# A change to a kernel

A Trainium2 kernel in raw Bass. Each change is traced through the code before it is run; then its result is given, and at the end why.

## The inputs

From the reference program:

~~~python
kernel_name = 'mk_xattn_ffn_d2_seqx_r8_913b9a'
~~~

The reference program's inputs, by name, type and shape:

~~~text
x: float32 [2, 256, 128]
ctx_1024: float32 [2, 512, 128]
mask_SxS2_ik0: int32 [256, 512]
L0_xattn_w_q: float32 [128, 128]
L0_xattn_b_q: float32 [128]
L0_xattn_w_k: float32 [128, 128]
L0_xattn_b_k: float32 [128]
L0_xattn_w_v: float32 [128, 128]
L0_xattn_b_v: float32 [128]
L0_xattn_w_out: float32 [128, 128]
L0_xattn_b_out: float32 [128]
L0_ffn_gate_w: float32 [16, 128]
L0_ffn_gate_bias: float32 [16]
L0_ffn_w1: float32 [16, 96, 128]
L0_ffn_w2: float32 [16, 128, 96]
L0_ffn_w3: float32 [16, 96, 128]
L0_ffn_ws1: float32 [96, 128]
L0_ffn_ws2: float32 [128, 96]
L0_ffn_ws3: float32 [96, 128]
L1_xattn_Wq: float32 [128, 128]
L1_xattn_bq: float32 [128]
L1_xattn_Wk: float32 [128, 128]
L1_xattn_bk: float32 [128]
L1_xattn_Wv: float32 [128, 128]
L1_xattn_bv: float32 [128]
L1_xattn_Wo: float32 [128, 128]
L1_xattn_bo: float32 [128]
L1_xattn_ln_g: float32 [128]
L1_xattn_ln_b: float32 [128]
L1_ffn_gate_w: float32 [128, 8]
L1_ffn_w1: float32 [8, 128, 256]
L1_ffn_b1: float32 [8, 256]
L1_ffn_ln1_g: float32 [8, 256]
L1_ffn_ln1_b: float32 [8, 256]
L1_ffn_w2: float32 [8, 256, 128]
L1_ffn_b2: float32 [8, 128]
L1_ffn_ln_g: float32 [128]
L1_ffn_ln_b: float32 [128]
~~~

## The kernel

This version passes the check below. Parts that the changes do not touch are left out, as marked.

~~~python
from contextlib import ExitStack
import numpy as np
import concourse.bass as bass
from concourse import mybir
F32, BF16, I32 = mybir.dt.float32, mybir.dt.bfloat16, mybir.dt.int32
ALU = mybir.AluOpType
ACT = mybir.ActivationFunctionType
AX = mybir.AxisListType
B, S, S2, D = 2, 256, 512, 128
H, DK = 16, 8
QT, KT = S // 128, S2 // 128
PARTS = 3
STACK = PARTS * PARTS * DK
MAX_ROW = 96
ROWS_K = MAX_ROW + PARTS
MG = 2
E0, I0 = 16, 96
T0 = E0 * I0 // 128
E1, H1 = 8, 256
GROUPS0 = 4
HG = 4
NG = H // HG
VW = 32
SCALE = float(DK) ** -0.5
EPS = 1e-5
MASKED = -float(2.0 ** 100)
LOWEST = -3.0e38
LAG = 5
PV_LAG = LAG + HG
HEADS = B * H
ROW_NAMES = ["bv0", "bo0", "bv1", "bo1", "lnf_g", "lnf_b"]
COL_BK0, COL_BQ0, COL_BK1, COL_BQ1, COL_LNG, COL_LNB, COL_G1 = 0, 1, 2, 3, 4, 5, 6
COL_B1 = COL_G1 + 2 * E1
NCOLS = COL_B1 + 2 * E1
def attention_ffn_kernel(nc, x, ctxT, mask, maskT, attn_w, cols, rows, gate_bias, ties, ident,
                         gate0, gate1, wg0, wu0, wd0, wsd0, select0, wu1, bu1, wd1, bd1, out):
    ctx = ExitStack()
    with ctx:
        def sb(name, shape, dt=F32):
            return ctx.enter_context(nc.sbuf_tensor(name, shape, dt))
        def sem(name):
            return ctx.enter_context(nc.semaphore(name))
        k_bounce = [nc.dram_tensor(f"k_bounce{i}", [PARTS, 128, S2], BF16, kind="Internal").ap()
                    for i in range(4)]
        q_bounce = [nc.dram_tensor(f"q_bounce{i}", [PARTS, PARTS, 128, S], BF16, kind="Internal").ap()
                    for i in range(4)]
        x_sb = sb("x_sb", [128, B, QT, D])
        ctxT_sb = sb("ctxT_sb", [128, B, S2])
        probs = sb("probs", [128, 2 * HG, KT * S])
        mask_q = probs[:, 0, :].bitcast(I32).rearrange("p (t k) -> p t k", t=QT)
        mask_k = probs[:, 1, :].bitcast(I32).rearrange("p (t q) -> p t q", t=KT)
# ... lines 52 to 55 left out
        W_K, W_Q, W_V, W_O = 0, 1, 2, 3
# ... lines 57 to 100 left out
        o_sb = sb("o_sb", [128, 2, S])
        rden = sb("rden", [128, QT, HG])
        att = [[sb(f"att{b}", [128, QT, D]) for b in range(B)],
               [shared_area[:, b * S:(b + 1) * S].rearrange("p (t d) -> p t d", t=QT) for b in range(B)]]
# ... lines 105 to 135 left out
        def late(at, size, pattern, **kw):
            return early[:, at:at + size].rearrange(pattern, **kw)
# ... lines 138 to 147 left out
        bank = ctx.enter_context(nc.psum_tensor("bank", [128, 8, 512], F32))
        MISC, OUT = 7, 6
# ... lines 150 to 215 left out
        def _(pe):
            mm = pe.matmul
            def misc(name):
                if use:
                    pe.wait_ge(misc_free, len(use))
                use[name] = len(use) + 1
            def k_projection(i):
                l, b = divmod(i, B)
                pe.wait_ge(ld[f"ctx{b}"], 16)
                pe.wait_ge(ld[f"aw{l}"], 16)
                mm(bank[:, i, :], aw[:, l, W_K, :], ctxT_sb[:, b, :], start=True, stop=True).then_inc(k_proj, 1)
            def v_projection(i, at):
                l, b = divmod(i, B)
                pe.wait_ge(ld[f"ctx{b}"], 16)
                pe.wait_ge(ld[f"aw{l}"], 16)
                for t in range(KT):
                    last = mm(bank[:, at, t * D:(t + 1) * D], ctxT_sb[:, b, t * 128:(t + 1) * 128],
                              aw[:, l, W_V, :], start=True, stop=True)
                last.then_inc(v_proj, 1)
            def transpose_tokens(n, b):
                pe.wait_ge(normed[n], QT * (b + 1))
                misc(f"xT_{n}{b}")
                for t in range(QT):
                    last = pe.transpose(bank[:, MISC, t * 128:(t + 1) * 128], norm[n][b][:, t, :], idf[:, :])
                last.then_inc(misc_ready, 1)
            def q_projection(l, b):
                n = ("a0", "a1n")[l]
                pe.wait_ge(xT_ready[n], b + 1)
                misc(f"q{l}{b}")
                mm(bank[:, MISC, 0:S], aw[:, l, W_Q, :], xT[n][b][:, :], start=True, stop=True).then_inc(misc_ready, 1)
            def score_rows(n, qt):
                l, b, h = n // HEADS, n % HEADS // H, n % H
                if n == 0 and qt == 0:
                    pe.wait_ge(first_stacked, 16 * (PARTS + 1))
                    pe.wait_ge(k_evacuated, 2)
                if h == (HG if n < H else 0) and qt == 0:
                    pe.wait_ge(k_stacked[l * B + b], 16 * PARTS)
                    pe.wait_ge(q_stacked[l * B + b], 16)
                if n >= 1:
                    pe.wait_ge(max_done, 2 * (n - 1) + qt + 1)
                mm(bank[:, qt, :], q_stack[0:STACK, b, h, qt * 128:(qt + 1) * 128],
                   k_stack[0:STACK, b, h, :], start=True, stop=True).then_inc(for_max, 1)
            def max_transpose(g):
                pe.wait_ge(max_parts, g + 1)
                if g == 0:
                    pe.wait_ge(consts_ready, 1)
                misc(f"max{g}")
                o = bank[MAX_ROW:ROWS_K, MISC, 0:MG * S // 2].bitcast(BF16)
                for j in range(MG):
                    for t in range(QT):
                        at = j * S + t * 128
                        last = pe.transpose(o[:, at:at + 128], max_part[:, g % 2, j, t, :], idb[:, :])
                last.then_inc(misc_ready, 1)
            def score_cols(n, kts):
                l, b, h = n // HEADS, n % HEADS // H, n % H
                if kts[0] == 0:
                    if n % MG == 0:
                        pe.wait_ge(max_copied, n // MG + 1)
                    if n == 0:
                        pe.wait_ge(ld["pad"], 16 * 3)
                        pe.wait_ge(k_evacuated, 4)
                        pe.wait_ge(mask_ready, 2)
                        pe.wait_ge(v_ready, 2)
                    if n == 1:
                        pe.wait_ge(v_ready, 3)
                    if n == HEADS:
                        pe.wait_ge(hid0_ready, B * (T0 // 2 + 1))
                    if n >= 2:
                        pe.wait_ge(exp_done, n - 1)
                at = 2 + 2 * (n % 2)
                for kt in kts:
                    o = bank[:, at + kt // 2, kt % 2 * S:(kt % 2 + 1) * S]
                    last = mm(o, k_stack[:, b, h, kt * 128:(kt + 1) * 128], q_stack[:, b, h, :],
                              start=True, stop=(l == 1))
                    if l == 0:
                        last = mm(o, idb[:, :], bias_k[:, kt, :], start=False, stop=True)
                if kts[-1] == KT - 1:
                    last.then_inc(scores_ready, 1)
            def values(g, kt):
                l, b = g // (B * NG), g % (B * NG) // NG
                if kt == 0:
                    pe.wait_ge(exp_done, HG * (g + 1))
                    pe.wait_ge(v_ready, 2 * B)
                    if g >= 1:
                        pe.wait_ge(o_copied, g)
                    if g == B * NG:
                        pe.wait_ge(res_ready[2], QT * B)
                for j in range(HG):
                    h = g % NG * HG + j
                    last = mm(bank[VW * j:VW * (j + 1), OUT, 0:S], v_ext[l][:, b * KT + kt, h * (DK + 1):h * (DK + 1) + VW],
                              probs[:, (g * HG + j) % (2 * HG), kt * S:(kt + 1) * S],
                              start=(kt == 0), stop=(kt == KT - 1))
                if kt == KT - 1:
                    last.then_inc(pv_done, 1)
            def o_transpose(g):
                pe.wait_ge(o_copied, g + 1)
                misc(f"o{g}")
                for t in range(QT):
                    last = pe.transpose(bank[:, MISC, t * 128:(t + 1) * 128], o_sb[:, g % 2, t * 128:(t + 1) * 128], idf[:, :])
                last.then_inc(misc_ready, 1)
            def att_transpose(l, b):
                pe.wait_ge(att_done, NG * (l * B + b + 1))
                misc(f"attT{l}{b}")
                for t in range(QT):
                    last = pe.transpose(bank[:, MISC, t * 128:(t + 1) * 128], att[l][b][:, t, :], idf[:, :])
                last.then_inc(misc_ready, 1)
            def out_projection(l, b):
                pe.wait_ge(attT_done, l * B + b + 1)
                misc(f"out{l}{b}")
                for t in range(QT):
                    last = mm(bank[:, MISC, t * D:(t + 1) * D], attT[l][b][:, t * 128:(t + 1) * 128], aw[:, l, W_O, :],
                              start=True, stop=True)
                last.then_inc(misc_ready, 1)
            def gate_logits(l, b):
                n, e, w = (("f0", E0, g0_sb), ("f1", E1, g1_sb))[l]
                pe.wait_ge(xT_ready[n], b + 1)
                pe.wait_ge(ld["router"], 16 * 4)
                misc(f"gate{l}{b}")
                for t in range(QT):
                    last = mm(bank[:, MISC, t * e:(t + 1) * e], xT[n][b][:, t * 128:(t + 1) * 128], w[:, :],
                              start=True, stop=True)
                last.then_inc(misc_ready, 1)
            def combine_transpose(l, b):
                pe.wait_ge(combined[l], b + 1)
                misc(f"c{l}{b}")
                for t in range(QT):
                    if l == 0:
                        o = bank[0:PARTS * E0, MISC, 0:128].bitcast(BF16)
                        last = pe.transpose(o[:, t * 128:(t + 1) * 128], c_part[:, t].rearrange("p a e -> p (a e)"), idb[:, :])
                    else:
                        last = pe.transpose(bank[0:E1, MISC, t * 128:(t + 1) * 128], combine[1][b][:, t, :], idf[:, :])
                last.then_inc(misc_ready, 1)
            def bias_down1(b):
                pe.wait_ge(c_ready[1], b + 1)
                misc(f"b2{b}")
                for t in range(QT):
                    last = mm(bank[:, MISC, t * D:(t + 1) * D], cT1[b][:, t * 128:(t + 1) * 128], bd1_sb[:, :],
                              start=True, stop=True)
                last.then_inc(misc_ready, 1)
            def up0(b, i):
                u = b * (T0 // 2 + 1) + i
                at = 2 + 2 * (u % 2)
                if i == 0 and b == 0:
                    pe.wait_ge(exp_done, HEADS)
                    pe.wait_ge(ld["wg0"], 16)
                    pe.wait_ge(ld["wu0"], 16)
                if i == 0:
                    pe.wait_ge(sel_ready, 1)
                    pe.wait_ge(c_ready[0], b + 1)
                shared = i == T0 // 2
                m = I0 if shared else 128
                if not shared:
                    misc(f"spread{u}")
                    for j in range(2):
                        last = mm(bank[:, MISC, j * S:(j + 1) * S], sel[:, 2 * i + j, :], c_rows[b][:, :], start=True, stop=True)
                    last.then_inc(misc_ready, 1)
                if u >= 2:
                    pe.wait_ge(hid0_ready, u - 1)
                for j in range(1 if shared else 2):
                    t = 2 * i + j
                    mm(bank[0:m, at + j, 0:S], wg0_sb[:, t * 128:t * 128 + m], xT["f0"][b][:, :], start=True, stop=True)
                    last = mm(bank[0:m, at + j, S:2 * S], wu0_sb[:, t * 128:t * 128 + m], xT["f0"][b][:, :], start=True, stop=True)
                last.then_inc(gu_ready, 1)
            def down0(b, i):
                u = b * (T0 // 2 + 1) + i
                shared = i == T0 // 2
                pe.wait_ge(hid0_ready, u + 1)
                if u == 0:
                    pe.wait_ge(o_copied, B * NG)
                    pe.wait_ge(ld["wd0"], 32)
                if b == 1 and i == 0:
                    pe.wait_ge(res_ready[2], QT)
                m = I0 if shared else 128
                for j in range(1 if shared else 2):
                    w = wsd0_sb[:, :] if shared else wd0_sb[:, 2 * i + j, :]
                    for t in range(QT):
                        last = mm(bank[:, OUT, t * D:(t + 1) * D], hid0[0:m, u % 2, j, t * 128:(t + 1) * 128], w,
                                  start=(i == 0 and j == 0 and t == 0), stop=shared, skip_group_check=True)
                last.then_inc(down0_done, 1)
            def up1(b, i):
                w = b * (E1 // 2) + i
                if w == 0:
                    pe.wait_ge(max_done, 4 * HEADS)
                    pe.wait_ge(exp_done, 2 * HEADS)
                    pe.wait_ge(ld["wu1"], 16)
                    pe.wait_ge(bu1_ready, 16 * PARTS)
                    pe.wait_ge(ones_ready, 1)
                if w >= 2:
                    pe.wait_ge(norm1_done, 4 * (w - 1))
                for t in range(QT):
                    o = bank[:, 2 * (w % 2) + t, :]
                    mm(o, xT["f1"][b][:, t * 128:(t + 1) * 128],
                       wu1_sb[:, 2 * i:2 * i + 2, :].rearrange("p e n -> p (e n)"), start=True, stop=False)
                    last = mm(o, ones_parts[:, 0:128], bu1_rows[:, 2 * i * H1:(2 * i + 2) * H1], start=False, stop=True)
                last.then_inc(up1_ready, 1)
            def transpose1(b, i):
                w = b * (E1 // 2) + i
                pe.wait_ge(norm1_done, 4 * (w + 1))
                if w >= 1:
                    pe.wait_ge(gelu_done, 4 * w)
                for e in range(2):
                    for half in range(2):
                        for t in range(QT):
                            at = half * S + t * 128
                            last = pe.transpose(bank[:, 4 + e, at:at + 128],
                                                hn1[:, w % 2, t, e, half * 128:(half + 1) * 128], idf[:, :])
                        last.then_inc(tr1_ready, 1)
            def down1(b, i):
                w = b * (E1 // 2) + i
                pe.wait_ge(gelu_done, 4 * (w + 1))
                if w == 0:
                    pe.wait_ge(o_copied, 2 * B * NG)
                    pe.wait_ge(ld["wd1"], 32)
                if w >= 1:
                    pe.wait_ge(acc_done, 4 * w)
                for e in range(2):
                    for t in range(QT):
                        for half in range(2):
                            last = mm(bank[:, OUT, (e * QT + t) * D:(e * QT + t + 1) * D],
                                      hid1[:, w % 2, 2 * e + half, t * 128:(t + 1) * 128],
                                      wd1_sb[:, 2 * (2 * i + e) + half, :], start=(half == 0), stop=(half == 1))
                last.then_inc(down1_done, 1)
            def attention(l, extra):
                for s in range(HEADS + PV_LAG):
                    n, m = l * HEADS + s, l * HEADS + s - LAG
                    if s < HEADS:
                        score_rows(n, 0)
                    if 0 <= s - LAG < HEADS:
                        score_cols(m, range(0, KT // 2))
                    if s < HEADS:
                        score_rows(n, 1)
                    if s % MG == 1 and 0 <= (s - 3) // MG < HEADS // MG:
                        max_transpose(l * HEADS // MG + (s - 3) // MG)
                    if 0 <= s - LAG < HEADS:
                        score_cols(m, range(KT // 2, KT))
                    if s % HG == PV_LAG % HG and s >= PV_LAG + HG:
                        o_transpose(l * B * NG + (s - PV_LAG) // HG - 1)
                    if s >= PV_LAG:
                        values(l * B * NG + (s - PV_LAG) // HG, (s - PV_LAG) % HG)
                    for f in extra.get(s, []):
                        f()
            k_projection(0)
            pe.wait_ge(ld["ident"], 16)
            transpose_tokens("a0", 0)
            q_projection(0, 0)
            k_projection(1)
            transpose_tokens("a0", 1)
            v_projection(0, 4)
            q_projection(0, 1)
            v_projection(1, 5)
            v_projection(2, OUT)
            k_projection(2)
            k_projection(3)
            pe.wait_ge(k_evacuated, 4)
            v_projection(3, 3)
            attention(0, {
                26: [lambda: att_transpose(0, 0)],
                27: [lambda: out_projection(0, 0)],
                31: [lambda: transpose_tokens("f0", 0)],
                32: [lambda: gate_logits(0, 0)],
                40: [lambda: combine_transpose(0, 0)],
            })
            def experts0(b, extra):
                for i in range(T0 // 2 + 1):
                    up0(b, i)
                    for f in extra.get(i, []):
                        f()
                    if i >= 1:
                        down0(b, i - 1)
                    for f in extra.get(i + 0.5, []):
                        f()
                down0(b, T0 // 2)
            experts0(0, {
                0: [lambda: o_transpose(B * NG - 1)],
                1: [lambda: att_transpose(0, 1)],
                1.5: [lambda: out_projection(0, 1)],
                2.5: [lambda: transpose_tokens("f0", 1)],
                3: [lambda: gate_logits(0, 1)],
                6.5: [lambda: combine_transpose(0, 1)],
            })
            experts0(1, {
                2: [lambda: transpose_tokens("a1n", 0)],
                3: [lambda: q_projection(1, 0)],
            })
            attention(1, {
                2: [lambda: transpose_tokens("a1n", 1)],
                4: [lambda: q_projection(1, 1)],
                26: [lambda: att_transpose(1, 0)],
                27: [lambda: out_projection(1, 0)],
                31: [lambda: transpose_tokens("f1", 0)],
                32: [lambda: gate_logits(1, 0)],
                36: [lambda: combine_transpose(1, 0)],
                38: [lambda: bias_down1(0)],
            })
            steps = [(b, i) for b in range(B) for i in range(E1 // 2)]
            tail = {0: [lambda: o_transpose(2 * B * NG - 1), lambda: att_transpose(1, 1)],
                    1: [lambda: out_projection(1, 1)],
                    2: [lambda: transpose_tokens("f1", 1), lambda: gate_logits(1, 1)],
                    3: [lambda: combine_transpose(1, 1), lambda: bias_down1(1)]}
            for k in range(len(steps) + 2):
                if k < len(steps):
                    up1(*steps[k])
                if 1 <= k <= len(steps):
                    transpose1(*steps[k - 1])
                if k >= 2:
                    down1(*steps[k - 2])
                for f in tail.get(k, []):
                    f()
        @block.vector
        def _(dve):
            steps = [0]
            def then(ins):
                steps[0] += 1
                ins.then_inc(dve_step, 1)
                dve.wait_ge(dve_step, steps[0])
            def noted(ins):
                steps[0] += 1
                ins.then_inc(dve_step, 1)
            tt, ts, copy = dve.tensor_tensor, dve.tensor_scalar, dve.tensor_copy
            def norm_stats(n, b, src):
                for t in range(QT):
                    (then if t == QT - 1 else noted)(dve.bn_stats(stats[:, t, :], src[:, t, :]))
                for t in range(QT):
                    dve.bn_aggr(mean_var[n, b][:, t, :], stats[:, t, :]).then_inc(var_ready[n], 1)
            def normalise(n, b, src):
                dve.wait_ge(rstd_ready[n], b + 1)
                for t in range(QT):
                    ins = ts(norm[n][b][:, t, :], src[:, t, :], mean_var[n, b][:, t, 0:1], rstd[n, b][:, t:t + 1],
                             ALU.subtract, ALU.mult)
                    if n in normed:
                        ins.then_inc(normed[n], 1)
                    else:
                        (then if t == QT - 1 else noted)(ins)
            def xT_copy(n, b):
                dve.wait_ge(misc_ready, use[f"xT_{n}{b}"])
                if n == "a1n":
                    then(ts(xT[n][b][:, :], bank[:, MISC, 0:S], col[:, COL_LNG:COL_LNG + 1],
                            col[:, COL_LNB:COL_LNB + 1], ALU.mult, ALU.add))
                else:
                    then(copy(xT[n][b][:, :], bank[:, MISC, 0:S]))
                dve.sem_inc(xT_ready[n], 1)
                dve.sem_inc(misc_free, 1)
            def q_split(l, b):
                i = l * B + b
                c = (COL_BQ0, COL_BQ1)[l]
                if l == 1:
                    dve.wait_ge(q_written[b], 16 * PARTS)
                dve.wait_ge(misc_ready, use[f"q{l}{b}"])
                then(ts(q_part[b][:, 0, :], bank[:, MISC, 0:S], col[:, c:c + 1], None, ALU.add))
                then(dve.scalar_tensor_tensor(out=q_rest[:, :], in0=bank[:, MISC, 0:S], scalar=col[:, c:c + 1],
                                              in1=q_part[b][:, 0, :], op0=ALU.add, op1=ALU.subtract))
                dve.sem_inc(misc_free, 1)
                then(copy(q_part[b][:, 1, :], q_rest[:, :]))
                tt(q_part[b][:, 2, :], q_rest[:, :], q_part[b][:, 1, :], ALU.subtract).then_inc(q_parts[i], 1)
            def v_copy(i, at):
                l, b = divmod(i, B)
                dve.wait_ge(v_proj, i + 1)
                dve.wait_ge(v_zeroed[l], 2)
                dve.wait_ge(ld["row"], 16)
                if i == 3:
                    dve.wait_ge(k_evacuated, 4)
                src = bank[:, at, :].rearrange("p (t h d) -> p t h d", t=KT, h=H)
                bias = row[:, ROW_NAMES.index(f"bv{l}"), :].rearrange("p (h d) -> p h d", h=H)
                for t in range(KT):
                    ins = tt(v_heads[l][:, b * KT + t, :, 0:DK], src[:, t], bias, ALU.add)
                    (then if t == KT - 1 else noted)(ins)
                dve.sem_inc(v_ready, 1)
            def head_max(n, qt):
                dve.wait_ge(for_max, 2 * n + qt + 1)
                g = n // MG
                if g >= 2 and n % MG == 0 and qt == 0:
                    dve.wait_ge(max_parts, g - 1)
                o = row_max[:, g % 2, n % MG, qt:qt + 1]
                if 2 * n + qt >= 2:
                    dve.wait_ge(max_done, 2 * n + qt - 1)
                if n < HEADS:
                    ins = dve.tensor_tensor_reduce(discard[:, qt, :], bank[:, qt, :], bias_q[:, qt, :], 1.0, LOWEST,
                                                   ALU.add, ALU.max, o)
                else:
                    ins = dve.tensor_reduce(o, bank[:, qt, :], AX.X, ALU.max)
                ins.then_inc(max_done, 1)
            def divide(g):
                l, b = g // (B * NG), g % (B * NG) // NG
                dve.wait_ge(misc_ready, use[f"o{g}"])
                src = bank[:, MISC, 0:S].rearrange("p (t j v) -> p t j v", t=QT, j=HG)
                then(dve.reciprocal(rden[:, :, :], src[:, :, :, DK]))
                o = att[l][b][:, :, g % NG * HG * DK:(g % NG + 1) * HG * DK].rearrange("p t (j d) -> p t j d", j=HG)
                then(tt(o, src[:, :, :, 0:DK], rden[:, :, :].unsqueeze(3).to_broadcast([128, QT, HG, DK]), ALU.mult))
                dve.sem_inc(att_done, 1)
                dve.sem_inc(misc_free, 1)
            def attT_copy(l, b):
                dve.wait_ge(misc_ready, use[f"attT{l}{b}"])
                then(copy(attT[l][b][:, :], bank[:, MISC, 0:S]))
                dve.sem_inc(attT_done, 1)
                dve.sem_inc(misc_free, 1)
            def add_attention(l, b):
                s = 2 * l
                dve.wait_ge(misc_ready, use[f"out{l}{b}"])
                dve.wait_ge(res_bias_ready[s], b + 1)
                r = res[s + 1][b]
                then(tt(r, bank[:, MISC, 0:S].rearrange("p (t d) -> p t d", t=QT), res_bias[s][b][:, :, :], ALU.add))
                dve.sem_inc(misc_free, 1)
                if s + 1 == 3:
                    dve.sem_inc(res_ready[3], 1)
                norm_stats(("f0", "f1")[l], b, r)
# ... lines 621 to 633 left out
            def route0(b, part):
                v = r_biased[:, :, :].rearrange("p t (g k) -> p t g k", g=GROUPS0)
                c = combine[0][b]
                if part == 0:
                    dve.wait_ge(gate_exp[0], b + 1)
                    dve.wait_ge(ld["router"], 16 * 4)
                    then(ts(r_exp[:, :, :], r_exp[:, :, :], 1.0, None, ALU.add))
                    then(dve.reciprocal(r_score[:, :, :], r_exp[:, :, :]))
                    for t in range(QT):
                        ins = tt(r_biased[:, t, :], r_score[:, t, :], gbias[:, :], ALU.add)
                        (then if t == QT - 1 else noted)(ins)
                    for i, (op, lo) in enumerate(((ALU.max, 0), (ALU.min, 0), (ALU.max, 2), (ALU.min, 2))):
                        ins = tt(r_pair[:, i], v[:, :, :, lo], v[:, :, :, lo + 1], op)
                        (then if i == 3 else noted)(ins)
                    noted(tt(r_top[:, 0], r_pair[:, 0], r_pair[:, 2], ALU.max))
                    noted(tt(r_top[:, 1], r_pair[:, 0], r_pair[:, 2], ALU.min))
                    then(tt(r_top[:, 2], r_pair[:, 1], r_pair[:, 3], ALU.max))
                    then(tt(r_top[:, 1], r_top[:, 1], r_top[:, 2], ALU.max))
                    then(tt(r_gsum[:, :, :], r_top[:, 0], r_top[:, 1], ALU.add))
                elif part == 1:
                    ranks(r_gsum[:, :, :], GROUPS0, r_ge, r_gt)
                    noted(ts(r_keep[:, :, :], r_rank[:, :, 0:GROUPS0], 2.0, None, ALU.is_lt))
                    then(ts(r_drop[:, :, :], r_rank[:, :, 0:GROUPS0], 2.0, LOWEST, ALU.is_ge, ALU.mult))
                    for t in range(QT):
                        keep = r_keep[:, t, :].unsqueeze(2).to_broadcast([128, GROUPS0, E0 // GROUPS0])
                        ins = tt(v[:, t], v[:, t], keep, ALU.mult)
                        (then if t == QT - 1 else noted)(ins)
                    for t in range(QT):
                        drop = r_drop[:, t, :].unsqueeze(2).to_broadcast([128, GROUPS0, E0 // GROUPS0])
                        ins = tt(v[:, t], v[:, t], drop, ALU.add)
                        (then if t == QT - 1 else noted)(ins)
                elif part == 2:
                    ranks(r_biased[:, :, :], E0, r_ge, r_gt)
                else:
                    then(dve.scalar_tensor_tensor(out=c[:, :, :], in0=r_rank[:, :, :], scalar=4.0, in1=r_score[:, :, :],
                                                  op0=ALU.is_lt, op1=ALU.mult))
                    then(dve.tensor_reduce(r_small[:, 0, :], c[:, :, :], AX.X, ALU.add))
                    then(ts(r_small[:, 0, :], r_small[:, 0, :], 1e-20, None, ALU.add))
                    then(dve.reciprocal(r_small[:, 1, :], r_small[:, 0, :]))
                    for t in range(QT):
                        ins = ts(c[:, t, :], c[:, t, :], r_small[:, 1, t:t + 1], 2.5, ALU.mult, ALU.mult)
                        (then if t == QT - 1 else noted)(ins)
                    then(copy(c_part[:, :, 0, :], c[:, :, :]))
                    then(tt(c_rest[:, :, :], c[:, :, :], c_part[:, :, 0, :], ALU.subtract))
                    then(copy(c_part[:, :, 1, :], c_rest[:, :, :]))
                    tt(c_part[:, :, 2, :], c_rest[:, :, :], c_part[:, :, 1, :], ALU.subtract).then_inc(combined[0], 1)
            def c_copy(l, b):
                dve.wait_ge(misc_ready, use[f"c{l}{b}"])
                if l == 0:
                    then(copy(c_rows[b][:, :], bank[0:PARTS * E0, MISC, 0:128].bitcast(BF16)))
                else:
                    then(copy(cT1[b][:, :], bank[0:E1, MISC, 0:S]))
                dve.sem_inc(c_ready[l], 1)
                dve.sem_inc(misc_free, 1)
            def gate_shift1(b):
                dve.wait_ge(misc_ready, use[f"gate1{b}"])
                src = bank[:, MISC, 0:QT * E1].rearrange("p (t e) -> p t e", t=QT)
                then(dve.tensor_reduce(r_small[:, 0, :], src, AX.X, ALU.max))
                then(tt(r_score[:, :, 0:E1], src, r_small[:, 0, :].unsqueeze(2).to_broadcast([128, QT, E1]), ALU.subtract))
                dve.sem_inc(misc_free, 1)
                dve.sem_inc(gate_in, 1)
            def route1(b):
                dve.wait_ge(gate_exp[1], b + 1)
                e = r_exp[:, :, 0:E1]
                then(dve.tensor_reduce(r_small[:, 0, :], e, AX.X, ALU.add))
                then(dve.reciprocal(r_small[:, 1, :], r_small[:, 0, :]))
                then(tt(r_score[:, :, 0:E1], e, r_small[:, 1, :].unsqueeze(2).to_broadcast([128, QT, E1]), ALU.mult))
                ranks(r_score[:, :, 0:E1], E1, r_ge, r_gt)
                c = combine[1][b]
                then(dve.scalar_tensor_tensor(out=c[:, :, :], in0=r_rank[:, :, 0:E1], scalar=2.0, in1=r_score[:, :, 0:E1],
                                              op0=ALU.is_lt, op1=ALU.mult))
                then(dve.tensor_reduce(r_small[:, 0, :], c[:, :, :], AX.X, ALU.add))
                then(dve.reciprocal(r_small[:, 1, :], r_small[:, 0, :]))
                tt(c[:, :, :], c[:, :, :], r_small[:, 1, :].unsqueeze(2).to_broadcast([128, QT, E1]), ALU.mult)\
                    .then_inc(combined[1], 1)
            def hidden0(b, i):
                u = b * (T0 // 2 + 1) + i
                at = 2 + 2 * (u % 2)
                dve.wait_ge(silu_done, u + 1)
                if u >= 2:
                    dve.wait_ge(down0_done, u - 1)
                if i == T0 // 2:
                    tt(hid0[0:I0, u % 2, 0, :], silu_g[0:I0, u % 2, 0, :], bank[0:I0, at, S:2 * S], ALU.mult)\
                        .then_inc(hid0_ready, 1)
                    return
                then(tt(gated[:, u % 2], silu_g[:, u % 2], bank[:, at:at + 2, S:2 * S], ALU.mult))
                dve.wait_ge(c_spread, b * (T0 // 2) + i + 1)
                tt(hid0[:, u % 2], gated[:, u % 2], c_sb[:, u % 2], ALU.mult).then_inc(hid0_ready, 1)
            def add_experts0(b):
                dve.wait_ge(down0_done, (b + 1) * (T0 // 2 + 1))
                for t in range(QT):
                    ins = tt(res[2][b][:, t, :], bank[:, OUT, t * D:(t + 1) * D], res[1][b][:, t, :], ALU.add)
                    ins.then_inc(res_ready[2], 1)
                dve.wait_ge(res_ready[2], QT * (b + 1))
                norm_stats("a1", b, res[2][b])
            def norm_twice(b):
                normalise("a1", b, res[2][b])
                norm_stats("a1n", b, norm["a1"][b])
                normalise("a1n", b, norm["a1"][b])
            def stats1(b, i):
                w = b * (E1 // 2) + i
                dve.wait_ge(up1_ready, w + 1)
                if w >= 2:
                    dve.wait_ge(rstd1_ready, w - 1)
                for t in range(QT):
                    for e in range(2):
                        k = 2 * t + e
                        ins = dve.bn_stats(st1[:, k, :], bank[:, 2 * (w % 2) + t, e * H1:(e + 1) * H1])
                        (then if k == 3 else noted)(ins)
                for k in range(4):
                    dve.bn_aggr(mv1[:, w % 2, k, :], st1[:, k, :]).then_inc(var1_ready, 1)
            def normalise1(b, i):
                w = b * (E1 // 2) + i
                dve.wait_ge(rstd1_ready, w + 1)
                if w >= 2:
                    dve.wait_ge(tr1_ready, 4 * (w - 1))
                for t in range(QT):
                    for e in range(2):
                        k = 2 * t + e
                        ts(hn1[:, w % 2, t, e, :], bank[:, 2 * (w % 2) + t, e * H1:(e + 1) * H1],
                           mv1[:, w % 2, k, 0:1], rs1[:, w % 2, k:k + 1], ALU.subtract, ALU.mult).then_inc(norm1_done, 1)
            def start_acc(b):
                dve.wait_ge(misc_ready, use[f"b2{b}"])
                then(tt(acc[b][:, :, :], bank[:, MISC, 0:S].rearrange("p (t d) -> p t d", t=QT), norm["f1"][b][:, :, :], ALU.add))
                dve.sem_inc(misc_free, 1)
            def accumulate1(b, i):
                w = b * (E1 // 2) + i
                dve.wait_ge(down1_done, w + 1)
                for e in range(2):
                    if e == 1:
                        dve.wait_ge(acc_done, 4 * w + QT)
                    elif i >= 1:
                        dve.wait_ge(acc_done, 4 * w)
                    for t in range(QT):
                        at = (e * QT + t) * D
                        dve.scalar_tensor_tensor(out=acc[b][:, t, :], in0=bank[:, OUT, at:at + D],
                                                 scalar=combine[1][b][:, t, 2 * i + e:2 * i + e + 1], in1=acc[b][:, t, :],
                                                 op0=ALU.mult, op1=ALU.add).then_inc(acc_done, 1)
            def last_stats(b):
                dve.wait_ge(acc_done, 4 * (E1 // 2) * (b + 1))
                norm_stats("out", b, acc[b])
            def finish(b):
                normalise("out", b, acc[b])
                g = row[:, ROW_NAMES.index("lnf_g"), :].unsqueeze(1).to_broadcast([128, QT, D])
                then(tt(norm["out"][b][:, :, :], norm["out"][b][:, :, :], g, ALU.mult))
                dve.wait_ge(res_bias_ready[3], b + 1)
                tt(result[:, b], norm["out"][b][:, :, :], res_bias[3][b][:, :, :], ALU.add).then_inc(stored_ready, 1)
            def attention(l, extra):
                for s in range(HEADS + PV_LAG):
                    n = l * HEADS + s
                    if s % HG == (PV_LAG + 1) % HG and s > PV_LAG + HG:
                        divide(l * B * NG + (s - PV_LAG) // HG - 1)
                    if s < HEADS:
                        head_max(n, 0)
                        head_max(n, 1)
                    for f in extra.get(s, []):
                        f()
            dve.wait_ge(ld["x"], 16)
            norm_stats("a0", 0, x_sb[:, 0])
            normalise("a0", 0, x_sb[:, 0])
            dve.wait_ge(ld["col"], 16)
            dve.wait_ge(k_evacuated, 1)
            dve.scalar_tensor_tensor(out=k_rest[0][:, :], in0=bank[:, 0, :], scalar=col[:, COL_BK0:COL_BK0 + 1],
                                     in1=k_part[0][:, 0, :], op0=ALU.add, op1=ALU.subtract).then_inc(k_rest_ready[0], 1)
            xT_copy("a0", 0)
            dve.wait_ge(k_second, 1)
            tt(k_part[0][:, 2, :], k_rest[0][:, :], k_part[0][:, 1, :], ALU.subtract).then_inc(k_parts[0], 1)
            q_split(0, 0)
            norm_stats("a0", 1, x_sb[:, 1])
            dve.wait_ge(ld["mask"], 32)
            ts(bias_q[:, :, :], mask_q[:, :, :], 0.0, MASKED, ALU.is_equal, ALU.mult).then_inc(mask_ready, 1)
            normalise("a0", 1, x_sb[:, 1])
            v_copy(0, 4)
            xT_copy("a0", 1)
            q_split(0, 1)
            dve.wait_ge(mask_ready, 1)
            def bias_for_cols():
                ts(bias_k[:, :, :], mask_k[:, :, :], 0.0, MASKED, ALU.is_equal, ALU.mult).then_inc(mask_ready, 1)
            attention(0, {
                0: [lambda: v_copy(3, 3)],
                1: [lambda: v_copy(1, 5)],
                2: [bias_for_cols],
                3: [lambda: v_copy(2, OUT)],
                26: [lambda: attT_copy(0, 0)],
                28: [lambda: add_attention(0, 0)],
                30: [lambda: normalise("f0", 0, res[1][0])],
                31: [lambda: xT_copy("f0", 0)],
                34: [lambda: route0(0, 0), lambda: route0(0, 1)],
                35: [lambda: route0(0, 2), lambda: route0(0, 3)],
                40: [lambda: c_copy(0, 0)],
            })
            def experts0(b, extra):
                for i in range(T0 // 2 + 1):
                    for f in extra.get(i, []):
                        f()
                    hidden0(b, i)
            experts0(0, {
                0: [lambda: divide(B * NG - 1)],
                1: [lambda: attT_copy(0, 1)],
                2: [lambda: add_attention(0, 1)],
                3: [lambda: normalise("f0", 1, res[1][1]), lambda: xT_copy("f0", 1)],
                4: [lambda: route0(1, 0)],
                5: [lambda: route0(1, 1), lambda: route0(1, 2)],
                6: [lambda: route0(1, 3)],
            })
            c_copy(0, 1)
            experts0(1, {
                0: [lambda: add_experts0(0), lambda: normalise("a1", 0, res[2][0]),
                    lambda: norm_stats("a1n", 0, norm["a1"][0])],
                1: [lambda: normalise("a1n", 0, norm["a1"][0])],
                2: [lambda: xT_copy("a1n", 0)],
                3: [lambda: q_split(1, 0)],
            })
            dve.wait_ge(sel_ready, 1)
            attention(1, {
                0: [lambda: add_experts0(1), lambda: norm_twice(1)],
                2: [lambda: xT_copy("a1n", 1)],
                4: [lambda: q_split(1, 1)],
                26: [lambda: attT_copy(1, 0)],
                28: [lambda: add_attention(1, 0)],
                30: [lambda: normalise("f1", 0, res[3][0])],
                31: [lambda: xT_copy("f1", 0)],
                32: [lambda: gate_shift1(0)],
                33: [lambda: route1(0)],
                36: [lambda: c_copy(1, 0)],
                38: [lambda: start_acc(0)],
            })
            steps1 = [(b, i) for b in range(B) for i in range(E1 // 2)]
            tail = {0: [lambda: divide(2 * B * NG - 1), lambda: attT_copy(1, 1)],
                    1: [lambda: add_attention(1, 1), lambda: normalise("f1", 1, res[3][1])],
                    2: [lambda: xT_copy("f1", 1), lambda: gate_shift1(1), lambda: route1(1)],
                    3: [lambda: c_copy(1, 1), lambda: start_acc(1)]}
            for k in range(len(steps1) + 2):
                if k < len(steps1):
                    stats1(*steps1[k])
                    normalise1(*steps1[k])
                if k >= 2:
                    accumulate1(*steps1[k - 2])
                    if steps1[k - 2][1] == E1 // 2 - 1:
                        last_stats(steps1[k - 2][0])
                        finish(steps1[k - 2][0])
                for f in tail.get(k, []):
                    f()
        @block.scalar
        def _(act):
            def k_evacuate(i):
                c = (COL_BK0, COL_BK1)[i // B]
                act.wait_ge(k_proj, i + 1)
                if i >= 1:
                    act.activation(k_full[i][:, :], bank[:, i, :], ACT.Identity, bias=col[:, c:c + 1])
                act.activation(k_part[i][:, 0, :], bank[:, i, :], ACT.Identity, bias=col[:, c:c + 1]).then_inc(k_evacuated, 1)
            def k_second_part(i):
                act.wait_ge(k_rest_ready[i], 1)
                act.copy(k_part[i][:, 1, :], k_rest[i][:, :]).then_inc(k_second, 1)
            act.dma_start(aw[:, 0], attn_w[:, 0]).then_inc(ld["aw0"], 16)
            act.dma_start(col[:, :], cols).then_inc(ld["col"], 16)
            act.dma_start(row[:, :, :], rows.to_broadcast([128, len(ROW_NAMES), D])).then_inc(ld["row"], 16)
            act.dma_start(aw[:, 1], attn_w[:, 1]).then_inc(ld["aw1"], 16)
            act.wait_ge(pad_ready, 2)
            act.dma_start(q_stack[STACK:MAX_ROW].rearrange("r b h s -> r (b h) s"),
                          zero_rows[:, 0:S].unsqueeze(1).to_broadcast([MAX_ROW - STACK, B * H, S])).then_inc(ld["pad"], 16)
            act.dma_start(k_stack[STACK:MAX_ROW].rearrange("r b h s -> r (b h) s"),
                          zero_rows[:, :].unsqueeze(1).to_broadcast([MAX_ROW - STACK, B * H, S2])).then_inc(ld["pad"], 16)
            act.dma_start(k_stack[MAX_ROW:ROWS_K].rearrange("r b h s -> r (b h) s"),
                          minus_ones[:, :].unsqueeze(1).to_broadcast([PARTS, B * H, S2])).then_inc(ld["pad"], 16)
            act.dma_start(sel_f[:, :, :], select0).then_inc(ld["sel"], 16)
            act.wait_ge(half_ready, 1)
            act.activation(table[:, :], minus_half[:, :], ACT.Exp)
            act.wait_ge(ld["col"], 16)
            k_evacuate(0)
            k_second_part(0)
            for i in range(1, 4):
                k_evacuate(i)
            for i in range(1, 4):
                k_second_part(i)
            act.wait_ge(ld["sel"], 16)
            act.copy(sel[:, :, :], sel_f[:, :, :]).then_inc(sel_ready, 1)
            def max_copy(g):
                b, h = g % (HEADS // MG) // (H // MG), g % (H // MG) * MG
                act.wait_ge(misc_ready, use[f"max{g}"])
                act.copy(q_stack[MAX_ROW:ROWS_K, b, h:h + MG, :].rearrange("p h s -> p (h s)"),
                         bank[MAX_ROW:ROWS_K, MISC, 0:MG * S // 2].bitcast(BF16)).then_inc(max_copied, 1)
                act.wait_ge(max_copied, g + 1)
                act.sem_inc(misc_free, 1)
            def exponentials(n):
                g = n // HG
                act.wait_ge(scores_ready, n + 1)
                if n >= 2 * HG:
                    act.wait_ge(pv_done, g - 1)
                at = 2 + 2 * (n % 2)
                act.activation(probs[:, n % (2 * HG), :], bank[:, at:at + 2, :].rearrange("p a n -> p (a n)"), ACT.Exp,
                               scale=SCALE).then_inc(exp_done, 1)
            def o_copy(g):
                act.wait_ge(pv_done, g + 1)
                if g >= 2:
                    act.wait_ge(misc_ready, use[f"o{g - 2}"])
                act.copy(o_sb[:, g % 2, :], bank[:, OUT, 0:S]).then_inc(o_copied, 1)
            def gate_exponential(l, b):
                e, src = (E0, bank[:, MISC, 0:QT * E0].rearrange("p (t e) -> p t e", t=QT)) if l == 0 else \
                    (E1, r_score[:, :, 0:E1])
                if l == 0:
                    act.wait_ge(misc_ready, use[f"gate0{b}"])
                else:
                    act.wait_ge(gate_in, b + 1)
                if b == 1:
                    act.wait_ge(combined[l], 1)
                elif l == 1:
                    act.wait_ge(combined[0], B)
                ins = act.activation(r_exp[:, :, 0:e], src, ACT.Exp, scale=(-1.0, 1.0)[l])
                ins.then_inc(gate_exp[l], 1)
                if l == 0:
                    act.wait_ge(gate_exp[l], b + 1)
                    act.sem_inc(misc_free, 1)
            def attention(l, extra):
                for s in range(HEADS + PV_LAG):
                    if s % MG == 1 and 0 <= (s - 3) // MG < HEADS // MG:
                        max_copy(l * HEADS // MG + (s - 3) // MG)
                    if 0 <= s - LAG < HEADS:
                        exponentials(l * HEADS + s - LAG)
                    if s % HG == (PV_LAG - 1) % HG and s >= PV_LAG:
                        o_copy(l * B * NG + (s - PV_LAG) // HG)
                    for f in extra.get(s, []):
                        f()
            def silu(b, i):
                u = b * (T0 // 2 + 1) + i
                at = 2 + 2 * (u % 2)
                if u >= 2:
                    act.wait_ge(hid0_ready, u - 1)
                if i < T0 // 2:
                    act.wait_ge(misc_ready, use[f"spread{u}"])
                    act.copy(c_sb[:, u % 2], bank[:, MISC, :].rearrange("p (j s) -> p j s", j=2)).then_inc(c_spread, 1)
                    act.wait_ge(c_spread, b * (T0 // 2) + i + 1)
                    act.sem_inc(misc_free, 1)
                act.wait_ge(gu_ready, u + 1)
                if i == T0 // 2:
                    ins = act.activation(silu_g[0:I0, u % 2, 0, :], bank[0:I0, at, 0:S], ACT.Silu)
# ... lines 970 to 1000 left out
        def _(pool):
            steps = [0]
            def then(ins):
                steps[0] += 1
                ins.then_inc(pool_step, 1)
                pool.wait_ge(pool_step, steps[0])
            def root(n, b):
                pool.wait_ge(var_ready[n], QT * (b + 1))
                then(pool.tensor_scalar(var_eps[:, :], mean_var[n, b][:, :, 1], EPS, None, ALU.add))
                pool.tensor_tensor(rstd[n, b][:, :], var_eps[:, :], minus_half[:, 0:QT], ALU.pow).then_inc(rstd_ready[n], 1)
            def add_row(s, b, name):
                r = row[:, ROW_NAMES.index(name), :].unsqueeze(1).to_broadcast([128, QT, D])
                pool.tensor_tensor(res_bias[s][b][:, :, :], res[s][b], r, ALU.add).then_inc(res_bias_ready[s], 1)
# ... lines 1014 to 1025 left out
            def max_split(g):
                pool.wait_ge(max_done, 2 * MG * (g + 1))
                if g >= 2:
                    pool.wait_ge(misc_ready, use[f"max{g - 2}"])
                m = row_max[:, g % 2]
                part = [max_part[:, g % 2, :, :, a] for a in range(PARTS)]
                then(pool.tensor_copy(part[0], m))
                then(pool.tensor_tensor(max_rest[:, :, :], m, part[0], ALU.subtract))
                then(pool.tensor_copy(part[1], max_rest[:, :, :]))
                pool.tensor_tensor(part[2], max_rest[:, :, :], part[1], ALU.subtract).then_inc(max_parts, 1)
# ... lines 1036 to 1051 left out
            pool.tensor_tensor(bu1_part[:, 2, :], bu1_rest[:, :], bu1_part[:, 1, :], ALU.subtract).then_inc(bu1_split, 1)
            for g in range(4, HEADS // MG):
                max_split(g)
                if MG * g + MG - 1 == 29:
# ... lines 1056 to 1064 left out
            add_row(2, 1, "bo1")
            for g in range(HEADS // MG, 2 * HEADS // MG):
                max_split(g)
                if MG * g + MG - 1 == HEADS + 29:
                    root("f1", 0)
            def root1(w):
                pool.wait_ge(var1_ready, 4 * (w + 1))
                then(pool.tensor_scalar(ve1[:, :], mv1[:, w % 2, :, 1], EPS, None, ALU.add))
                pool.tensor_tensor(rs1[:, w % 2, :], ve1[:, :], minus_half[:, :], ALU.pow).then_inc(rstd1_ready, 1)
# ... lines 1074 to 1087 left out
        def _(sp):
# ... lines 1089 to 1094 left out
            def k_out(i):
                sp.wait_ge(k_parts[i], 1)
                sp.dma_start(k_bounce[i].rearrange("a p s -> p a s"), k_part[i][:, :, :]).then_inc(k_written[i], 16)
            def k_in(i, heads, signal):
                sp.wait_ge(k_written[i], 16)
                for a in range(PARTS):
                    sp.dma_start(k_stack[a * PARTS * DK:(a + 1) * PARTS * DK, i % B, heads, :],
                                 k_bounce[i].rearrange("j (d h) s -> (j d) h s", h=H)[:, heads, :]).then_inc(signal, 16)
            def q_out(i):
                sp.wait_ge(q_parts[i], 1)
                for a in range(PARTS):
                    sp.dma_start(q_bounce[i][:, a].rearrange("a p s -> p a s"), q_part[i % B][:, :, :])\
                        .then_inc(q_written[i], 16)
            def q_in(i, heads, signal):
                sp.wait_ge(q_written[i], 16 * PARTS)
                sp.dma_start(q_stack[0:STACK, i % B, heads, :],
                             q_bounce[i].rearrange("i j (d h) s -> (i j d) h s", h=H)[:, heads, :]).then_inc(signal, 16)
            first, rest, every = slice(0, HG), slice(HG, H), slice(0, H)
            k_out(0)
            q_out(0)
# ... lines 1115 to 1137 left out
            for a in range(PARTS):
                sp.dma_start(bu1_rows[a:a + 1, :].rearrange("o (p c) -> o p c", p=128),
                             bu1_part[:, a, :]).then_inc(bu1_ready, 16)
            sp.wait_ge(scores_ready, HEADS)
            for i in range(B, 2 * B):
                k_in(i, every, k_stacked[i])
# ... lines 1144 to 1154 left out
def kernel(**inputs):
# ... lines 1156 to 1158 left out
    def head_minor(w):
        return w.reshape(H, DK, *w.shape[1:]).swapaxes(0, 1).reshape(w.shape)
    def proj(l):
        q, k, v, o = (("L0_xattn_w_q", "L0_xattn_w_k", "L0_xattn_w_v", "L0_xattn_w_out"),
                      ("L1_xattn_Wq", "L1_xattn_Wk", "L1_xattn_Wv", "L1_xattn_Wo"))[l]
        return np.stack([head_minor(a[k]).T, head_minor(a[q]).T, a[v].T, a[o].T], axis=1)
# ... lines 1165 to 1173 left out
    select = np.tile((expert_of_row[None] == index[:, None, None]).astype(np.float32), (PARTS, 1, 1))
# ... lines 1175 to 1199 left out
    args = [nc.dram_tensor(k, v.shape, mybir.dt.from_np(v.dtype), kind="ExternalInput").ap() for k, v in arrays.items()]
    args.append(nc.dram_tensor("out_0", (B, S, D), F32, kind="ExternalOutput").ap())
# ... lines 1202 to 1205 left out
~~~

## The check

Each version is built for the chip and then run in the instruction-level simulator with its race detector on. The run must end, and the outputs must be finite and agree with the reference within bounds. A version can fail by a data race, a semaphore race, a deadlock, NaN or inf, wrong values, a read of memory that it has not written, or a refusal by the build. The simulator fills memory that was never written with NaN and refuses most reads of bytes that still belong to an earlier tile.

## Change 1, to the kernel above

~~~diff
--- before.py
+++ after.py
@@ -448,7 +448,7 @@
                         max_transpose(l * HEADS // MG + (s - 3) // MG)
                     if 0 <= s - LAG < HEADS:
                         score_cols(m, range(KT // 2, KT))
-                    if s % HG == PV_LAG % HG and s >= PV_LAG + HG:
+                    if s % HG == (PV_LAG + 1) % HG and s >= PV_LAG + HG:
                         o_transpose(l * B * NG + (s - PV_LAG) // HG - 1)
                     if s >= PV_LAG:
                         values(l * B * NG + (s - PV_LAG) // HG, (s - PV_LAG) % HG)
@@ -469,8 +469,8 @@
             pe.wait_ge(k_evacuated, 4)
             v_projection(3, 3)
             attention(0, {
-                26: [lambda: att_transpose(0, 0)],
-                27: [lambda: out_projection(0, 0)],
+                27: [lambda: att_transpose(0, 0)],
+                28: [lambda: out_projection(0, 0)],
                 31: [lambda: transpose_tokens("f0", 0)],
                 32: [lambda: gate_logits(0, 0)],
                 40: [lambda: combine_transpose(0, 0)],
@@ -500,8 +500,8 @@
             attention(1, {
                 2: [lambda: transpose_tokens("a1n", 1)],
                 4: [lambda: q_projection(1, 1)],
-                26: [lambda: att_transpose(1, 0)],
-                27: [lambda: out_projection(1, 0)],
+                27: [lambda: att_transpose(1, 0)],
+                28: [lambda: out_projection(1, 0)],
                 31: [lambda: transpose_tokens("f1", 0)],
                 32: [lambda: gate_logits(1, 0)],
                 36: [lambda: combine_transpose(1, 0)],
@@ -781,10 +781,13 @@
             def attention(l, extra):
                 for s in range(HEADS + PV_LAG):
                     n = l * HEADS + s
-                    if s % HG == (PV_LAG + 1) % HG and s > PV_LAG + HG:
+                    if s % HG == (PV_LAG + 2) % HG and s > PV_LAG + HG:
                         divide(l * B * NG + (s - PV_LAG) // HG - 1)
                     if s < HEADS:
                         head_max(n, 0)
+                    for f in extra.get(s - 0.5, []):
+                        f()
+                    if s < HEADS:
                         head_max(n, 1)
                     for f in extra.get(s, []):
                         f()
@@ -814,8 +817,8 @@
                 1: [lambda: v_copy(1, 5)],
                 2: [bias_for_cols],
                 3: [lambda: v_copy(2, OUT)],
-                26: [lambda: attT_copy(0, 0)],
-                28: [lambda: add_attention(0, 0)],
+                27.5: [lambda: attT_copy(0, 0)],
+                28.5: [lambda: add_attention(0, 0)],
                 30: [lambda: normalise("f0", 0, res[1][0])],
                 31: [lambda: xT_copy("f0", 0)],
                 34: [lambda: route0(0, 0), lambda: route0(0, 1)],
@@ -849,8 +852,8 @@
                 0: [lambda: add_experts0(1), lambda: norm_twice(1)],
                 2: [lambda: xT_copy("a1n", 1)],
                 4: [lambda: q_split(1, 1)],
-                26: [lambda: attT_copy(1, 0)],
-                28: [lambda: add_attention(1, 0)],
+                27.5: [lambda: attT_copy(1, 0)],
+                28.5: [lambda: add_attention(1, 0)],
                 30: [lambda: normalise("f1", 0, res[3][0])],
                 31: [lambda: xT_copy("f1", 0)],
                 32: [lambda: gate_shift1(0)],
~~~

### Trace

1. The diff, hunk by hunk.
 - PE `attention`: `o_transpose` moves from `s % HG == PV_LAG % HG` to `(PV_LAG + 1) % HG`. It touches bank MISC (7), `misc_ready`, `misc_free`, `o_copied`, `o_sb`.
 - PE extras, l=0: `att_transpose` 26→27, `out_projection` 27→28. Both use MISC, `att_done`, `attT_done`.
 - PE extras, l=1: the same two moves. Keys 36 and 38 stay.
 - DVE `attention`: `divide` moves to `(PV_LAG + 2) % HG`, and an extra slot `s - 0.5` opens between `head_max(n, 0)` and `head_max(n, 1)`.
 - DVE extras, l=0: `attT_copy` 26→27.5, `add_attention` 28→28.5.
 - DVE extras, l=1: the same moves. Keys 36 (`c_copy`) and 38 (`start_acc`) stay.

2. Group indices. PV_LAG = 9, HG = 4, HEADS = 32, so s runs 0..40. `o_transpose` now fires at s%4 = 2, s >= 13: 14, 18, 22, 26, 30, 34, 38. With (s-9)//4 - 1 these give 0, 1, 2, 3, 4, 5, 6. `divide` fires at s%4 = 3, s > 13: 15, 19, ..., 39, giving 0..6. The last group is still handled outside the loop. No group is lost or repeated, and the l=1 groups are 8..14.

3. The half-step keys. `extra.get(s - 0.5)` meets 27.5 at s = 28 and 28.5 at s = 29. Integer keys never match a half value, so each lambda runs once. The second `if s < HEADS` keeps `head_max(n, 1)` guarded; at s = 28 and 29 it is true.

4. The MISC discipline. `misc(name)` does `pe.wait_ge(misc_free, len(use))`, so each use of bank 7 waits until every earlier use has been freed. An o-use is freed only by `divide`'s `dve.sem_inc(misc_free, 1)`; a max-use by ACT's `max_copy`. There is no surplus increment: each use has one release. The order of consumers on DVE must therefore agree with PE's order of uses. The next steps compare the two orders.

5. First trips. PE uses max5 at s = 13, o0 at s = 14, max6 at s = 15. o0 needs `o_copied` 1, from ACT `o_copy(0)` at s = 12. DVE runs `divide(0)` at the start of s = 15, before `head_max(15, 0)`, and it needs only PE's s = 14. max6 then gets its count. This closes.

6. Middle trip, l=0, s = 26..29. PE: o3 (26), max12 (27), attT00 (end of 27), out00 (end of 28), max13 (29).
 - `att_transpose` waits `att_done` 4, and `divide(3)` is at DVE s = 27 start, so this is met.
 - `attT_copy` sits after `head_max(28, 0)`. That needs `for_max` 57, from `score_rows(28, 0)`, which PE issues after attT00. PE's `out_projection` then waits `attT_done` 1, which DVE supplies before `head_max(28, 1)`. PE's `score_rows(28, 1)` waits `max_done` 56, from head 27. No cycle.
 - Could `max_transpose(13)` block? It waits for out00 to be freed. `add_attention` comes after `head_max(29, 0)`, whose matmul precedes `max_transpose(13)` on PE. It does not need `score_rows(29, 1)`. The half slot closes this one.

7. The f0 chain. `add_attention` calls `norm_stats("f0", 0, ...)` before `head_max(29, 1)`. `normalise("f0", 0, ...)` at DVE s = 30 waits for `rstd_ready`. The printed pool lines show a hook after the `max_split` with head 29, but its l=0 body is left out; the l=1 one is `root("f1", 0)` after `max_split` with `max_done` through head 29. Those maxima are done at DVE s = 29, so the l=1 chain is ready. Then o4 at PE s = 30, `divide(4)` at DVE s = 31, max14 at PE s = 31 line up.

8. End of l=0. PE: max15 (33), o5 (34), o6 (38), c00 (40). DVE: `route0` parts 0 and 1 at 34, `divide(5)` at 35 start, parts 2 and 3 at 35, `divide(6)` at 39 start, `c_copy(0, 0)` at 40. c00 waits for o6, which `divide(6)` frees before `c_copy` is reached. The orders agree.

9. End of l=1, s = 33..37. PE: max31 (33), o13 (34), c10 (36, an extra). DVE: `route1(0)` at 33, `divide(13)` at 35, `c_copy(1, 0)` at 36. c10 finds o13 freed at DVE s = 35. The orders agree.

10. End of l=1, s = 38. Does the unmoved key 38 still fit?
 - PE at s = 38: 38 % 4 = 2, so `o_transpose(14)` is issued (8 + 29//4 - 1 = 14) and takes a MISC use. `values(15, 1)` follows, since (38-9)%4 = 1. Then `38: [lambda: bias_down1(0)]` runs `misc("b20")`, which waits until o14 has been freed.
 - DVE at s = 38: 38 % 4 is 2, not 3, so there is no `divide`. s >= HEADS, so there is no `head_max`. Then `38: [lambda: start_acc(0)]` runs `dve.wait_ge(misc_ready, use["b20"])`.
 - `divide(14)`, the only release of o14, stands at the start of DVE s = 39, behind `start_acc(0)`.

 Before the change, o14 was at PE s = 37 and `divide(14)` at the start of DVE s = 38, ahead of `start_acc`, so the wait could be met.

11. Could another increment satisfy either wait? `misc_ready` reaches `use["b20"]` only when `bias_down1`'s last matmul completes, and later PE uses come after it on the queue. The Trainium skill's page on TensorE says matmuls start and complete in program order; only weight loads are pulled ahead, so nothing bypasses the wait. For `misc_free`, ACT's releases each stand for an earlier use already counted, and later uses do not exist until PE moves on. DVE is held at its own wait; the skill's VectorE queue is strict FIFO. PE waits for DVE and DVE waits for PE. The cycle holds on every schedule, independent of timing and of the omitted lines.

12. Data hazards on the moved accesses, briefly. `o_copy(g)` still waits `misc_ready` of o{g-2} before rewriting `o_sb`. `divide` still waits on its own use before reading MISC, and MISC is not rewritten until freed. `att_transpose` still waits `att_done`. No unordered pair appears before the stall.

13. Weighing. The moves themselves are consistent through l=0 and through s = 37 of l=1. In l=1 at s = 38, PE waits in `bias_down1(0)` for o14 to be freed, while DVE waits in `start_acc(0)` for `bias_down1(0)`, with `divide(14)` behind it. Nothing found fails earlier, and this fault is certain. The forecast is a deadlock late in the second attention.

Verdict before the run: it deadlocks (chance of passing: 2 in 100).

### Result

The version deadlocked.

~~~text
DeadlockException: Deadlock detected!
simulate(): machine quiescent with 53 timeline(s) still parked — deadlock:
  core 0 I-1655: parked on SemWait { wait: SyncWait { sync_type: semaphore, id: 163, ant_name: Some("misc_free"), wait_mode: sem_ge_imm, wait_value: Some(82), wait_reg: None }, receive_overhead_ns: 29 }
  core 0 I-2909: parked on SemWait { wait: SyncWait { sync_type: semaphore, id: 162, ant_name: Some("misc_ready"), wait_mode: sem_ge_imm, wait_value: Some(83), wait_reg: None }, receive_overhead_ns: 7 }
  core 0 I-3701: parked on SemWait { wait: SyncWait { sync_type: semaphore, id: 170, ant_name: Some("pv_done"), wait_mode: sem_ge_imm, wait_value: Some(16), wait_reg: None }, receive_overhead_ns: 4 }
[cut]
~~~

## Trying a fix

Step 10 found this fault. The `misc_free` wait for 82 is PE's in `misc("b20")`, whose 82nd earlier use is o14; the `misc_ready` wait for 83 is `start_acc(0)` on DVE. ACT's `pv_done` 16 follows from PE's stop. The message is cut. `start_acc(0)` must follow `divide(14)`.

~~~diff
--- before.py
+++ after.py
@@ -860,5 +860,5 @@
                 33: [lambda: route1(0)],
                 36: [lambda: c_copy(1, 0)],
-                38: [lambda: start_acc(0)],
+                39: [lambda: start_acc(0)],
             })
             steps1 = [(b, i) for b in range(B) for i in range(E1 // 2)]
~~~

At s = 39 DVE first runs `divide(14)`, whose transpose PE issued at s = 38; its increment brings `misc_free` to 82. PE then issues `bias_down1(0)` and `start_acc(0)` gets `misc_ready` 83, restoring the DVE order from before the change. `start_acc(0)` still precedes the tail's `divide(15)` and the first `accumulate1`. No count changes. The remaining risk is a fault in left-out lines or in the tail, which the stalled run did not reach. Chance of passing: 93 in 100.

The patched version passed the check.

The pass confirms that the wait cycle at s = 38 is gone and that the tail, unreached before, runs clean in the simulator; the patched version was not run on a chip. It cures the fault and keeps every move of change 1. `start_acc(0)` now comes at s = 39, while PE's `bias_down1(0)`, still at s = 38, waits there for `divide(14)`. By the same order, moving that key to 39 as well would also do (not run).

## Why change 1 failed

The rule comes from the code: bank MISC has one release per use, and `pe.wait_ge(misc_free, len(use))` demands all earlier releases, so DVE must reach each of its own releases before any wait that depends on the next use. Before change 1, `divide(14)` began DVE's s = 38, ahead of `start_acc(0)`.

A chip would hang too (not run): the Trainium skill gives VectorE a strict FIFO queue and matmuls in program order, and the waits sit in program order.

The trace in hindsight. The forecast was right, and for the real cause: steps 10 and 11 decide the case and hold. Step 11's doubt, whether another increment could meet either wait, is settled by the stall itself.
Step 6 credits the half slot with too much: PE issues `score_rows(29, 1)` before `max_transpose(13)`, so an `add_attention` after `head_max(29, 1)` would not have blocked it either.
Step 7 touches a Pool body that is left out for l = 0. It says so; the stall in the second attention shows that the first one got through, and the pass of the patched version bears out the rest.

To carry over. When a producer or releaser moves by one loop step, recheck every extra keyed to a fixed step that shares the same bank: compare, step by step, the order in which one engine takes uses with the order in which the other frees them, the unmoved keys included.
